# A change to a kernel

A Trainium2 kernel in Tile for eight cores. Each change is traced through the code before it is run; then its result is given, and at the end why.

## The inputs

From the reference program:

~~~python
kernel_name = 'mk_conv_seq_d1_conv_nhwc256_f00ea6'
~~~

The reference program's inputs, by name, type and shape, before any split over the cores:

~~~text
x: bfloat16 [16, 64, 64, 256]
L0_conv_qkv_w: bfloat16 [256, 768]
L0_conv_qkv_b: bfloat16 [768]
L0_conv_proj_w: bfloat16 [256, 256]
L0_conv_proj_b: bfloat16 [256]
L0_conv_n1_w: bfloat16 [256]
L0_conv_n1_b: bfloat16 [256]
L0_conv_n2_w: bfloat16 [256]
L0_conv_n2_b: bfloat16 [256]
L0_conv_mlp_w1: bfloat16 [256, 512]
L0_conv_mlp_b1: bfloat16 [512]
L0_conv_mlp_w2: bfloat16 [512, 256]
L0_conv_mlp_b2: bfloat16 [256]
~~~

## The kernel

This version passes the check below.

~~~python
import numpy as np
import concourse.bass as bass
import concourse.tile as tile
from concourse import mybir
from concourse.libnrt import ArmIdentity
from concourse.kernels.custom_comms.operand import get_peer_info
BF = mybir.dt.bfloat16
F32 = mybir.dt.float32
U16 = mybir.dt.uint16
ACT = mybir.ActivationFunctionType
ALU = mybir.AluOpType
POOL = mybir.EngineType.Pool
SP = mybir.EngineType.SP
NARM = 512
Q0 = [0, 9, 18, 27, 36, 45, 54]
QN = [9, 9, 9, 9, 9, 9, 10]
K0 = [0, 8, 17, 26, 35, 44, 53]
GROUPS = [[0, 1, 2, 3], [4, 5, 6]]
STYPE = [0, 1, 1, 1, 1, 1, 2]
SCALE = 32 ** -0.5
BIG = -30000.0
def input_shard_spec():
    return {"x": (("core_a", "core_b", "hbm"), None, None, None)}
def _rel(s, i):
    return min(max(i - 1, 0), 61) - K0[s]
def _mask_tables():
    left = np.zeros((128, 128), np.float32)
    for r in range(9):
        for a in range(11):
            for b in range(11):
                if not (r <= a <= r + 2):
                    left[r, a * 11 + b] = BIG
                if not (r <= b <= r + 2):
                    left[9 + r, a * 11 + b] = BIG
    offs = {}
    cols = []
    o = 0
    for ty, s in ((0, 0), (1, 1), (2, 6)):
        for gi, g in enumerate(GROUPS):
            offs[(ty, gi)] = o
            for blk in g:
                for i in range(Q0[s], Q0[s] + QN[s]):
                    for j in range(Q0[blk], Q0[blk] + QN[blk]):
                        v = np.zeros(32, np.float32)
                        v[_rel(s, i)] = 1.0
                        v[9 + _rel(blk, j)] = 1.0
                        cols.append(v)
                        o += 1
    right = np.stack(cols, axis=1)
    l4 = np.zeros((128, 128), np.float32)
    r4 = np.zeros((128, o), np.float32)
    for g in range(4):
        l4[32 * g:32 * g + 32] = left[:32]
        r4[32 * g:32 * g + 32] = right
    return l4, r4, offs, o
def kernel(tc, ins, outs):
    nc = tc.nc
    I = {k.replace("L0_conv_", ""): v for k, v in ins.items()}
    x2d = I["x"].rearrange("b h w c -> (b h w) c")
    out2d = outs[0].rearrange("b h w c -> (b h w) c")
    l4, r4, moffs, mtot = _mask_tables()
    l4_d = nc.inline_tensor(l4, name="mask_left")
    r4_d = nc.inline_tensor(r4, name="mask_right")
    eye_d = nc.inline_tensor(np.eye(128, dtype=np.float32), name="eye128")
    log2pa = {}
    for k in range(NARM):
        a = ArmIdentity(k, n=NARM)
        log2pa[(a.node_id_4, a.logical)] = a.pa
    from contextlib import ExitStack
    es = ExitStack()
    with es:
        sb = lambda name, bufs: es.enter_context(tc.sbuf_pool(name=name, bufs=bufs))
        es.enter_context(tc.manual_schedule(engines={mybir.EngineType.Activation}))
        cp = sb("const", 1)
        xp = sb("xp", 16)
        hp = sb("hp", 3)
        h2p = sb("h2p", 4)
        qkp = sb("qkp", 2)
        wp_ = sb("wp_", 1)
        vp = sb("vp", 2)
        pp = sb("pp", 2)
        rp = sb("rp", 2)
        tp = sb("tp", 2)
        gp = sb("gp", 4)
        op = sb("op", 2)
        sp = sb("sp", 2)
        psS = es.enter_context(tc.psum_pool(name="psS", bufs=1))
        psO = es.enter_context(tc.psum_pool(name="psO", bufs=1))
        psW = es.enter_context(tc.psum_pool(name="psW", bufs=2))
        xT = [[xp.tile([128, 2, 512], BF, name=f"xT{i}_{j}", tag="xT") for j in range(8)] for i in range(2)]
        def load(img):
            for j in range(8):
                nc.sync.dma_start_transpose(xT[img][j][:], x2d[img * 4096 + j * 512: img * 4096 + (j + 1) * 512, :])
        def const(shape, dt, name):
            return cp.tile(shape, dt, name=name)
        wqkv_raw = gp.tile([128, 2, 768], BF, name="wqkv_raw", tag="G")
        w1_raw = gp.tile([128, 2, 512], BF, name="w1_raw", tag="G")
        wqkv = const([128, 2, 768], BF, "wqkv")
        wp = const([128, 2, 256], BF, "wp")
        w1 = const([128, 2, 512], BF, "w1")
        w2 = const([128, 4, 256], BF, "w2")
        vecs = const([128, 18], BF, "vecs")
        vecf = const([128, 18], F32, "vecf")
        b1c = const([128, 4], BF, "b1c")
        b2b = const([128, 2, 256], BF, "b2b")
        ident = const([128, 128], BF, "ident")
        ml = const([128, 128], BF, "ml")
        mr = const([128, mtot], BF, "mr")
        ones = const([128, 32], BF, "ones")
        qkb = const([128, 2], F32, "qkb")
        pbe = const([128, 2], F32, "pbe")
        b1e = const([128, 4], F32, "b1e")
        vbb = const([128, 2], BF, "vbb")
        SET = "natural_log_exp_and_others"
        load(0)
        nc.scalar.preload_act_table_set(SET)
        with nc.allow_non_contiguous_dma("small vectors"):
            nc.scalar.dma_start(wqkv_raw[:], I["qkv_w"].rearrange("(k p) m -> p k m", p=128))
            for nm, c, n in (("n1_w", 0, 2), ("n1_b", 2, 2), ("n2_w", 4, 2), ("n2_b", 6, 2), ("qkv_b", 8, 6), ("proj_b", 14, 2)):
                nc.scalar.dma_start(vecs[:, c:c + n], I[nm].rearrange("(m p) -> p m", p=128))
            nc.gpsimd.dma_start(ml[:], l4_d[:])
            nc.gpsimd.dma_start(mr[:], r4_d[:])
            nc.gpsimd.dma_start(ident[:], eye_d[:])
            nc.sync.dma_start(wp[:], I["proj_w"].rearrange("(k p) m -> p k m", p=128))
            nc.sync.dma_start(w1_raw[:], I["mlp_w1"].rearrange("(k p) m -> p k m", p=128))
            nc.sync.dma_start(w2[:], I["mlp_w2"].rearrange("(k p) m -> p k m", p=128))
            nc.sync.dma_start(b1c[:], I["mlp_b1"].rearrange("(m p) -> p m", p=128))
            for t in range(2):
                nc.sync.dma_start(b2b[:, t, :], I["mlp_b2"][:].partition_broadcast(128))
        load(1)
        nc.vector.memset(ones[:], 1.0)
        nc.vector.tensor_copy(vecf[:, 0:16], vecs[:, 0:16])
        for k in range(2):
            nc.vector.tensor_scalar(wqkv[:, k, :], wqkv_raw[:, k, :], vecf[:, k:k + 1], None, op0=ALU.mult)
        def fold_bias(dst, w, m, src, add):
            pb = psW.tile([128, 512], F32, name="pw", tag="w")
            for k in range(2):
                nc.tensor.matmul(pb[:, 0:1], w[:, k, m * 128:(m + 1) * 128], src[k], start=(k == 0), stop=(k == 1))
            nc.vector.tensor_tensor(dst, pb[:, 0:1], add, op=ALU.add)
        def fold1():
            n1b = [vecs[:, 2 + k:3 + k] for k in range(2)]
            for m in range(2):
                fold_bias(qkb[:, m:m + 1], wqkv_raw, m, n1b, vecf[:, 8 + m:9 + m])
            for m in range(2):
                fold_bias(vbb[:, m:m + 1], wqkv_raw, 4 + m, n1b, vecf[:, 12 + m:13 + m])
        def fold2():
            for k in range(2):
                nc.vector.tensor_scalar(w1[:, k, :], w1_raw[:, k, :], vecf[:, 4 + k:5 + k], None, op0=ALU.mult)
            for m in range(2):
                fold_bias(pbe[:, m:m + 1], wp, m, [vbb[:, k:k + 1] for k in range(2)], vecf[:, 14 + m:15 + m])
            for m in range(4):
                fold_bias(b1e[:, m:m + 1], w1_raw, m, [vecs[:, 6 + k:7 + k] for k in range(2)], b1c[:, m:m + 1])
        class Asinh:
            def __init__(self, dst, src, before=None):
                self.dst, self.src, self.before = dst, src, before
            def prep(self):
                if self.before:
                    self.before()
                self.u = tp.tile([128, 2, 512], F32, name="u", tag="u")
                nc.gpsimd.tensor_tensor(self.u[:], self.src[:], self.src[:], op=ALU.mult)
            def p1(self):
                u, x = self.u, self.src
                nc.scalar.activation(u[:], u[:], ACT.Ln, bias=1.0)
                nc.scalar.activation(u[:], u[:], ACT.Exp, scale=0.5)
                sg = tp.tile([128, 2, 512], BF, name="sg", tag="sg")
                nc.vector.tensor_scalar(sg[:].bitcast(U16), x[:].bitcast(U16), 0x7FFF, None, op0=ALU.bitwise_and)
                nc.vector.tensor_tensor(u[:], sg[:], u[:], op=ALU.add)
            def p2(self):
                u, x = self.u, self.src
                sg = tp.tile([128, 2, 512], BF, name="sg", tag="sg")
                d = self.dst
                L = tp.tile([128, 2, 512], BF, name="L", tag="L")
                nc.scalar.activation(L[:], u[:], ACT.Ln)
                nc.vector.tensor_scalar(sg[:].bitcast(U16), x[:].bitcast(U16), 0x8000, 0x3F80, op0=ALU.bitwise_and, op1=ALU.bitwise_or)
                v = lambda t: t[:].rearrange("p k (r c) -> p k r c", c=64)
                nc.gpsimd.tensor_tensor(d, v(L), v(sg), op=ALU.mult)
        big = lambda nm: hp.tile([128, 64, 2, 64], BF, name=nm, tag="h")
        h1 = [None, None]
        A = [None, None]
        H2 = {}
        G = {}
        def a1(img, j):
            return Asinh(h1[img][:, 8 * j:8 * j + 8].rearrange("p r k c -> p k r c"), xT[img][j])
        def proj(img, j):
            for m in range(2):
                ps = psW.tile([128, 512], F32, name="pw", tag="w")
                for hh in range(2):
                    nc.tensor.matmul(ps[:].rearrange("p (r c) -> p r c", c=64), wp[:, hh, m * 128:(m + 1) * 128],
                                     A[img][:, 8 * j:8 * j + 8, hh, :], start=(hh == 0), stop=(hh == 1))
                xt = xT[img][j]
                nc.vector.scalar_tensor_tensor(xt[:, m, :], ps[:], pbe[:, m:m + 1], xt[:, m, :], op0=ALU.add, op1=ALU.add)
        def a2(img, j):
            H2[img, j] = h = h2p.tile([128, 2, 512], BF, name=f"h2_{img}_{j}", tag="h2")
            return Asinh(h[:].rearrange("p k (r c) -> p k r c", c=64), xT[img][j], before=lambda: proj(img, j))
        def qkv(img, s):
            hv = h1[img]
            Kt = qkp.tile([128, 2, 7, 121], BF, name="Kt", tag="K")
            Qt = qkp.tile([128, 2, 640], BF, name="Qt", tag="Q")
            Vt = vp.tile([128, 7, 256], BF, name="Vt", tag="V")
            Wt = wp_.tile([128, 2, 7, 121], BF, name="Wt", tag="W")
            work = []
            def window(b):
                nc.gpsimd.tensor_copy(Wt[:, :, b, :].rearrange("p k (r c) -> p k r c", c=11),
                                      hv[:, K0[s]:K0[s] + 11, :, K0[b]:K0[b] + 11].rearrange("p r k c -> p k r c"))
            def kproj(hh, b0, nb):
                ps = psW.tile([128, 512], F32, name="pw", tag="w")
                for k in range(2):
                    nc.tensor.matmul(ps[:, :nb * 121], wqkv[:, k, (2 + hh) * 128:(3 + hh) * 128],
                                     Wt[:, k, b0:b0 + nb, :].rearrange("p b t -> p (b t)"), start=(k == 0), stop=(k == 1))
                nc.vector.tensor_copy(Kt[:, hh, b0:b0 + nb, :].rearrange("p b t -> p (b t)"), ps[:, :nb * 121])
            def qproj(hh, r0, nr):
                ps = psW.tile([128, 512], F32, name="pw", tag="w")
                for k in range(2):
                    nc.tensor.matmul(ps[:, :nr * 64].rearrange("p (r c) -> p r c", c=64), wqkv[:, k, hh * 128:(hh + 1) * 128],
                                     hv[:, Q0[s] + r0:Q0[s] + r0 + nr, k, :], start=(k == 0), stop=(k == 1))
                nc.vector.tensor_scalar(Qt[:, hh, r0 * 64:(r0 + nr) * 64], ps[:, :nr * 64], qkb[:, hh:hh + 1], None, op0=ALU.add)
            def vproj(b0, nb):
                ps = psW.tile([128, 512], F32, name="pw", tag="w")
                for b in range(nb):
                    for k in range(2):
                        nc.tensor.matmul(ps[:121, b * 256:(b + 1) * 256], Wt[:, k, b0 + b, :], wqkv[:, k, 512:768], start=(k == 0), stop=(k == 1))
                nc.vector.tensor_copy(Vt[:121, b0:b0 + nb, :], ps[:121, :nb * 256].rearrange("p (b c) -> p b c", b=nb))
            def w4():
                for b in range(7):
                    window(b)
            n2 = QN[s] - 5
            work = [w4,
                    lambda: (qproj(0, 0, 5), qproj(0, 5, n2)),
                    lambda: (kproj(0, 0, 4), kproj(0, 4, 3)),
                    lambda: (vproj(0, 2), vproj(2, 2)),
                    lambda: (vproj(4, 2), vproj(6, 1)),
                    lambda: (qproj(1, 0, 5), qproj(1, 5, n2)),
                    lambda: (kproj(1, 0, 4), kproj(1, 4, 3))]
            return (Qt, Kt, Vt), work
        class HG:
            def __init__(self, img, s, gi, hh, QKV):
                self.img, self.s, self.gi, self.hh = img, s, gi, hh
                self.Qt, self.Kt, self.Vt = QKV
                self.grp = GROUPS[gi]
                self.nr = QN[s]
                self.offs = {}
                o = 0
                for b in self.grp:
                    self.offs[b] = o
                    o += self.nr * QN[b]
                self.n = o
            def scores(self):
                n, nr, hh, offs = self.n, self.nr, self.hh, self.offs
                mo = moffs[(STYPE[self.s], self.gi)]
                Qv = self.Qt[:].rearrange("p h (r c) -> p h r c", c=64)
                self.S = S = psS.tile([128, 4, 512], F32, name="S", tag="S")
                for g in range(4):
                    nc.tensor.matmul(S[:121, g, :n], ml[32 * g:32 * g + 18, :121], mr[32 * g:32 * g + 18, mo:mo + n],
                                     start=True, stop=False, tile_position=(32 * g, 0))
                for b in self.grp:
                    w = QN[b]
                    for g in range(4):
                        nc.tensor.matmul(S[:121, g, offs[b]:offs[b] + nr * w],
                                         self.Kt[32 * g:32 * g + 32, hh, b, :],
                                         Qv[32 * g:32 * g + 32, hh, 0:nr, Q0[b]:Q0[b] + w],
                                         start=False, stop=(b == self.grp[-1]), tile_position=(32 * g, 0))
            def exp(self):
                n = self.n
                self.P = P = pp.tile([128, 4, 360], BF, name="P", tag="P")
                nc.scalar.activation(P[:121, :, :n], self.S[:121, :, :n], ACT.Exp, scale=SCALE)
            def pv(self):
                n, nr, hh, offs, P = self.n, self.nr, self.hh, self.offs, self.P
                self.O = O = psO.tile([128, 512], F32, name="O", tag="O")
                self.D = D = psO.tile([128, 512], F32, name="D", tag="D")
                for g in range(4):
                    nc.tensor.matmul(D[32 * g:32 * g + 32, :n], ones[:121, :32], P[:121, g, :n],
                                     start=True, stop=True, tile_position=(0, 32 * g))
                for b in self.grp:
                    w = QN[b]
                    for g in range(4):
                        nc.tensor.matmul(O[32 * g:32 * g + 32, offs[b]:offs[b] + nr * w],
                                         self.Vt[:121, b, hh * 128 + 32 * g:hh * 128 + 32 * g + 32],
                                         P[:121, g, offs[b]:offs[b] + nr * w],
                                         start=True, stop=True, tile_position=(0, 32 * g))
            def norm(self):
                n, nr, hh, s, O = self.n, self.nr, self.hh, self.s, self.O
                r = rp.tile([128, 360], F32, name="r", tag="r")
                nc.scalar.activation(r[:, :n], self.D[:, :n], ACT.Ln)
                nc.scalar.activation(r[:, :n], r[:, :n], ACT.Exp, scale=-1.0)
                rows = A[self.img][:, Q0[s]:Q0[s] + nr, hh]
                runs = [(0, 4)] if self.gi == 0 else [(4, 2), (6, 1)]
                for b0, nb in runs:
                    w, lo = QN[b0], self.offs[b0]
                    hi = lo + nb * nr * w
                    src = lambda t: t[:, lo:hi].rearrange("p (b r c) -> p b r c", b=nb, c=w)
                    nc.vector.tensor_tensor(rows[:, :, Q0[b0]:Q0[b0] + nb * w].rearrange("p r (b c) -> p b r c", c=w),
                                            src(O), src(r), op=ALU.mult)
        def mlp1(img, j):
            g = gp.tile([128, 4, 512], BF, name="G", tag="G")
            S = psS.tile([128, 4, 512], F32, name="S", tag="S")
            h2 = H2[img, j]
            for m in range(4):
                for k in range(2):
                    nc.tensor.matmul(S[:, m, :], w1[:, k, m * 128:(m + 1) * 128], h2[:, k, :], start=(k == 0), stop=(k == 1))
                nc.scalar.activation(g[:, m, :], S[:, m, :], ACT.Gelu, bias=b1e[:, m:m + 1])
            G[img, j] = g
        def gelu_batch(img, js):
            nc.scalar.preload_act_table_set("gelu_and_others")
            for j in js:
                mlp1(img, j)
            nc.scalar.preload_act_table_set(SET)
        def mlp2(img, j, i):
            g, xt = G[img, j], xT[img][j]
            ps = psW.tile([128, 512], F32, name="pw", tag="w")
            for t in range(2):
                for k in range(4):
                    nc.tensor.matmul(ps[:, t * 256:(t + 1) * 256], g[:, k, i * 256 + t:i * 256 + 256:2], w2[:, k, :], start=(k == 0), stop=False)
                for c in range(2):
                    nc.tensor.matmul(ps[:, t * 256 + c * 128:t * 256 + (c + 1) * 128],
                                     xt[:, c, i * 256 + t:i * 256 + 256:2], ident[:], start=False, stop=(c == 1))
            ot = op.tile([128, 512], BF, name="ot", tag="ot")
            nc.vector.tensor_tensor(ot[:], ps[:], b2b[:].rearrange("p t c -> p (t c)"), op=ALU.add)
            send(img, j * 512 + i * 256, ot)
        def send(img, tok, ot):
            st = sp.tile([128, 7, 512], BF, name="st", tag="st")
            dst = lambda q: out2d[(q * 2 + img) * 4096 + tok:(q * 2 + img) * 4096 + tok + 256, :].rearrange("(p t) c -> p (t c)", t=2)
            with tc.collective(replica_groups=[list(range(8))], shared_outs=[st[:]], sems=1, alternate_barrier_sems=True) as cc:
                sem = cc.sems[0]
                for arm in tc.SwitchCoreId([POOL, SP], n=NARM):
                    r = arm.logical % 8
                    base = arm.logical - r
                    root = log2pa[(arm.node_id_4, base)]
                    if r != 0:
                        pi = get_peer_info(arm.pa, root)
                        cc.remote_dma(st[:, r - 1, :], ot[:], remote_sem=sem, pid=pi.peer_pid,
                                      routing_id=pi.peer_routing_id, dma_engine_mask=pi.peer_dma_mask)
                    else:
                        tot = sum(bin(get_peer_info(log2pa[(arm.node_id_4, base + q)], arm.pa).peer_dma_mask).count("1") for q in range(1, 8))
                        cc.wait_entry_barrier(synchronizes=[st[:]])
                        cc.wait_inc(sem, tot, acquire=[st[:]])
                        nc.sync.dma_start(dst(0), ot[:])
                        for q in range(1, 8):
                            nc.sync.dma_start(dst(q), st[:, q - 1, :])
        class Fill:
            def __init__(self, units):
                self.todo = [*units]
                self.half = False
                self.ready = False
            def step(self):
                if not self.todo:
                    return
                unit = self.todo[0]
                if not self.half:
                    if not self.ready:
                        unit.prep()
                    unit.p1()
                    self.half = True
                    self.ready = False
                    if len(self.todo) > 1:
                        self.todo[1].prep()
                        self.ready = True
                else:
                    unit.p2()
                    self.half = False
                    self.todo.pop(0)
            def add(self, units):
                first = not self.todo
                self.todo += units
                if self.todo and not self.ready and not (self.half and len(self.todo) < 2):
                    self.todo[1 if self.half else 0].prep()
                    self.ready = True
            def drain(self, n=99):
                while self.todo and n:
                    self.step()
                    n -= 1
        fill = Fill([])
        h1[0] = big("h1_0")
        fill.add([a1(0, 0), a1(0, 1), a1(0, 2)])
        fill.drain(1)
        fold1()
        fill.drain()
        A[0] = big("A0")
        h1[1] = big("h1_1")
        units = {}
        for s in range(5):
            units[s] = [(a1, 0, s + 3)]
            units[7 + s] = [(a1, 1, s + 3)]
        units[5] = [(a1, 1, 0), (a1, 1, 1)]
        units[6] = [(a1, 1, 2)]
        units[7] += [(a2, 0, 0)]
        units[8] += [(a2, 0, 1), (a2, 0, 2)]
        units[9] += [(a2, 0, 3)]
        units[10] += [(a2, 0, 4)]
        units[11] += [(a2, 0, 5), (a2, 0, 6)]
        units[12] = [(a2, 0, 7)]
        units[13] = []
        gelu_after = {9: (0, range(0, 4)), 12: (0, range(4, 8))}
        pieces = {10: [(0, 0, 0), (0, 0, 1), (0, 1, 0)], 11: [(0, 1, 1), (0, 2, 0), (0, 2, 1)],
                  12: [(0, 3, 0), (0, 3, 1)], 13: [(0, 4, 0), (0, 4, 1), (0, 5, 0), (0, 5, 1)]}
        nxt, work = qkv(0, 0)
        for w in work:
            w()
        hgs = []
        prev = None
        cur = [HG(0, 0, gi, hh, nxt) for hh in range(2) for gi in range(2)]
        cur[0].scores()
        for g in range(14):
            img, s = divmod(g, 7)
            if g == 7:
                A[1] = big("A1")
                fold2()
            if g + 1 < 14:
                nxt, work = qkv(*divmod(g + 1, 7))
                work[0]()
                work = work[1:]
                after = [HG(*divmod(g + 1, 7), gi, hh, nxt) for hh in range(2) for gi in range(2)]
            else:
                work, after = [], []
            fill.add([f(a, b) for f, a, b in units[g]])
            steps = 2 * len(units[g])
            pcs = [*pieces.get(g, [])]
            wq = [*work]
            for i in range(4):
                hg = cur[i]
                hg.exp()
                if i < 3:
                    cur[i + 1].scores()
                elif after:
                    while wq:
                        wq.pop(0)()
                    if g not in gelu_after:
                        after[0].scores()
                if prev:
                    prev.norm()
                hg.pv()
                prev = hg
                for _ in range(2):
                    if wq and i < 3:
                        wq.pop(0)()
                if pcs:
                    mlp2(*pcs.pop(0))
                k = (steps * (i + 1)) // 4 - (steps * i) // 4
                fill.drain(k)
            cur = after
            if g in gelu_after:
                im, js = gelu_after[g]
                gelu_batch(im, js)
                after[0].scores()
        prev.norm()
        mlp2(0, 6, 0)
        mlp2(0, 6, 1)
        mlp2(0, 7, 0)
        mlp2(0, 7, 1)
        last = None
        for js in (range(0, 2), range(2, 5), range(5, 8)):
            fill.add([a2(1, j) for j in js])
            fill.drain()
            gelu_batch(1, js)
            for j in js:
                mlp2(1, j, 0)
                mlp2(1, j, 1)
~~~

## The check

Each version is built for the chip and then run in the instruction-level simulator with its race detector on. The run must end, and the outputs must be finite and agree with the reference within bounds. A version can fail by a data race, a semaphore race, a deadlock, NaN or inf, wrong values, a read of memory that it has not written, or a refusal by the build. The simulator fills memory that was never written with NaN and refuses most reads of bytes that still belong to an earlier tile. Tile gives a tile its slot at its first write; tiles of one tag take their slots in the order in which the code first writes them, while other ready work may be reordered; a deadlock over slots is found when the kernel is built. The race detector takes semaphore waits and drains, with what follows from them, as order. Queue order serves between TensorE's matmuls and transposes, except in the row-tile case below; on another engine it does not order a compute instruction's write after an earlier compute instruction's read, whatever the distance. It also counts as data races, when nothing orders them, two engines on one PSUM bank and 32-partition quadrant, reads included; two matmuls from different row tiles of one tiling mode into one bank and quadrant; and two Pool instructions in which different Q7 cores both read or both write the same 16 partitions, the cores being counted from each operand's start partition. A wait on an engine's compute instruction covers its earlier compute instructions. Most reads of SBUF or PSUM bytes last written under another tensor's name are refused, padding included.

## Change 1, to the kernel above

~~~diff
--- before.py
+++ after.py
@@ -70,13 +70,13 @@
     es = ExitStack()
     with es:
         sb = lambda name, bufs: es.enter_context(tc.sbuf_pool(name=name, bufs=bufs))
-        es.enter_context(tc.manual_schedule(engines={mybir.EngineType.Activation}))
+        es.enter_context(tc.manual_schedule(engines={mybir.EngineType.Activation, mybir.EngineType.PE}))
         cp = sb("const", 1)
         xp = sb("xp", 16)
         hp = sb("hp", 3)
         h2p = sb("h2p", 4)
         qkp = sb("qkp", 2)
-        wp_ = sb("wp_", 1)
+        wp_ = sb("wp_", 2)
         vp = sb("vp", 2)
         pp = sb("pp", 2)
         rp = sb("rp", 2)
@@ -87,6 +87,7 @@
         psS = es.enter_context(tc.psum_pool(name="psS", bufs=1))
         psO = es.enter_context(tc.psum_pool(name="psO", bufs=1))
         psW = es.enter_context(tc.psum_pool(name="psW", bufs=2))
+        S = psS.tile([128, 4, 512], F32, name="S", tag="S")
         xT = [[xp.tile([128, 2, 512], BF, name=f"xT{i}_{j}", tag="xT") for j in range(8)] for i in range(2)]
         def load(img):
             for j in range(8):
@@ -112,14 +113,24 @@
         b1e = const([128, 4], F32, "b1e")
         vbb = const([128, 2], BF, "vbb")
         SET = "natural_log_exp_and_others"
-        load(0)
+        def load(img, js):
+            for j in js:
+                nc.sync.dma_start_transpose(xT[img][j][:], x2d[img * 4096 + j * 512: img * 4096 + (j + 1) * 512, :])
+        load(0, range(2))
         nc.scalar.preload_act_table_set(SET)
         with nc.allow_non_contiguous_dma("small vectors"):
-            nc.scalar.dma_start(wqkv_raw[:], I["qkv_w"].rearrange("(k p) m -> p k m", p=128))
-            for nm, c, n in (("n1_w", 0, 2), ("n1_b", 2, 2), ("n2_w", 4, 2), ("n2_b", 6, 2), ("qkv_b", 8, 6), ("proj_b", 14, 2)):
-                nc.scalar.dma_start(vecs[:, c:c + n], I[nm].rearrange("(m p) -> p m", p=128))
+            vec = lambda nm, c, n: nc.gpsimd.dma_start(vecs[:, c:c + n], I[nm].rearrange("(m p) -> p m", p=128))
+            nc.sync.dma_start(wqkv_raw[:], I["qkv_w"].rearrange("(k p) m -> p k m", p=128))
+            vec("n1_w", 0, 2)
+            vec("n1_b", 2, 2)
+            vec("qkv_b", 8, 6)
+            load(0, range(2, 4))
             nc.gpsimd.dma_start(ml[:], l4_d[:])
             nc.gpsimd.dma_start(mr[:], r4_d[:])
+            load(0, range(4, 8))
+            vec("n2_w", 4, 2)
+            vec("n2_b", 6, 2)
+            vec("proj_b", 14, 2)
             nc.gpsimd.dma_start(ident[:], eye_d[:])
             nc.sync.dma_start(wp[:], I["proj_w"].rearrange("(k p) m -> p k m", p=128))
             nc.sync.dma_start(w1_raw[:], I["mlp_w1"].rearrange("(k p) m -> p k m", p=128))
@@ -127,11 +138,13 @@
             nc.sync.dma_start(b1c[:], I["mlp_b1"].rearrange("(m p) -> p m", p=128))
             for t in range(2):
                 nc.sync.dma_start(b2b[:, t, :], I["mlp_b2"][:].partition_broadcast(128))
-        load(1)
+        load(1, range(8))
         nc.vector.memset(ones[:], 1.0)
-        nc.vector.tensor_copy(vecf[:, 0:16], vecs[:, 0:16])
-        for k in range(2):
-            nc.vector.tensor_scalar(wqkv[:, k, :], wqkv_raw[:, k, :], vecf[:, k:k + 1], None, op0=ALU.mult)
+        def fold0():
+            nc.vector.tensor_copy(vecf[:, 0:4], vecs[:, 0:4])
+            nc.vector.tensor_copy(vecf[:, 8:14], vecs[:, 8:14])
+            for k in range(2):
+                nc.vector.tensor_scalar(wqkv[:, k, :], wqkv_raw[:, k, :], vecf[:, k:k + 1], None, op0=ALU.mult)
         def fold_bias(dst, w, m, src, add):
             pb = psW.tile([128, 512], F32, name="pw", tag="w")
             for k in range(2):
@@ -144,6 +157,8 @@
             for m in range(2):
                 fold_bias(vbb[:, m:m + 1], wqkv_raw, 4 + m, n1b, vecf[:, 12 + m:13 + m])
         def fold2():
+            nc.vector.tensor_copy(vecf[:, 4:8], vecs[:, 4:8])
+            nc.vector.tensor_copy(vecf[:, 14:16], vecs[:, 14:16])
             for k in range(2):
                 nc.vector.tensor_scalar(w1[:, k, :], w1_raw[:, k, :], vecf[:, 4 + k:5 + k], None, op0=ALU.mult)
             for m in range(2):
@@ -151,13 +166,14 @@
             for m in range(4):
                 fold_bias(b1e[:, m:m + 1], w1_raw, m, [vecs[:, 6 + k:7 + k] for k in range(2)], b1c[:, m:m + 1])
         class Asinh:
-            def __init__(self, dst, src, before=None):
+            def __init__(self, dst, src, before=None, eng=None):
                 self.dst, self.src, self.before = dst, src, before
+                self.eng = eng or nc.gpsimd
             def prep(self):
                 if self.before:
                     self.before()
                 self.u = tp.tile([128, 2, 512], F32, name="u", tag="u")
-                nc.gpsimd.tensor_tensor(self.u[:], self.src[:], self.src[:], op=ALU.mult)
+                self.eng.tensor_tensor(self.u[:], self.src[:], self.src[:], op=ALU.mult)
             def p1(self):
                 u, x = self.u, self.src
                 nc.scalar.activation(u[:], u[:], ACT.Ln, bias=1.0)
@@ -173,14 +189,14 @@
                 nc.scalar.activation(L[:], u[:], ACT.Ln)
                 nc.vector.tensor_scalar(sg[:].bitcast(U16), x[:].bitcast(U16), 0x8000, 0x3F80, op0=ALU.bitwise_and, op1=ALU.bitwise_or)
                 v = lambda t: t[:].rearrange("p k (r c) -> p k r c", c=64)
-                nc.gpsimd.tensor_tensor(d, v(L), v(sg), op=ALU.mult)
+                self.eng.tensor_tensor(d, v(L), v(sg), op=ALU.mult)
         big = lambda nm: hp.tile([128, 64, 2, 64], BF, name=nm, tag="h")
         h1 = [None, None]
         A = [None, None]
         H2 = {}
         G = {}
-        def a1(img, j):
-            return Asinh(h1[img][:, 8 * j:8 * j + 8].rearrange("p r k c -> p k r c"), xT[img][j])
+        def a1(img, j, eng=None):
+            return Asinh(h1[img][:, 8 * j:8 * j + 8].rearrange("p r k c -> p k r c"), xT[img][j], eng=eng)
         def proj(img, j):
             for m in range(2):
                 ps = psW.tile([128, 512], F32, name="pw", tag="w")
@@ -226,10 +242,10 @@
             n2 = QN[s] - 5
             work = [w4,
                     lambda: (qproj(0, 0, 5), qproj(0, 5, n2)),
+                    lambda: (qproj(1, 0, 5), qproj(1, 5, n2)),
                     lambda: (kproj(0, 0, 4), kproj(0, 4, 3)),
                     lambda: (vproj(0, 2), vproj(2, 2)),
                     lambda: (vproj(4, 2), vproj(6, 1)),
-                    lambda: (qproj(1, 0, 5), qproj(1, 5, n2)),
                     lambda: (kproj(1, 0, 4), kproj(1, 4, 3))]
             return (Qt, Kt, Vt), work
         class HG:
@@ -248,7 +264,6 @@
                 n, nr, hh, offs = self.n, self.nr, self.hh, self.offs
                 mo = moffs[(STYPE[self.s], self.gi)]
                 Qv = self.Qt[:].rearrange("p h (r c) -> p h r c", c=64)
-                self.S = S = psS.tile([128, 4, 512], F32, name="S", tag="S")
                 for g in range(4):
                     nc.tensor.matmul(S[:121, g, :n], ml[32 * g:32 * g + 18, :121], mr[32 * g:32 * g + 18, mo:mo + n],
                                      start=True, stop=False, tile_position=(32 * g, 0))
@@ -262,7 +277,7 @@
             def exp(self):
                 n = self.n
                 self.P = P = pp.tile([128, 4, 360], BF, name="P", tag="P")
-                nc.scalar.activation(P[:121, :, :n], self.S[:121, :, :n], ACT.Exp, scale=SCALE)
+                nc.scalar.activation(P[:121, :, :n], S[:121, :, :n], ACT.Exp, scale=SCALE)
             def pv(self):
                 n, nr, hh, offs, P = self.n, self.nr, self.hh, self.offs, self.P
                 self.O = O = psO.tile([128, 512], F32, name="O", tag="O")
@@ -292,7 +307,6 @@
                                             src(O), src(r), op=ALU.mult)
         def mlp1(img, j):
             g = gp.tile([128, 4, 512], BF, name="G", tag="G")
-            S = psS.tile([128, 4, 512], F32, name="S", tag="S")
             h2 = H2[img, j]
             for m in range(4):
                 for k in range(2):
@@ -370,87 +384,83 @@
                     n -= 1
         fill = Fill([])
         h1[0] = big("h1_0")
-        fill.add([a1(0, 0), a1(0, 1), a1(0, 2)])
+        fill.add([a1(0, 0, nc.vector), a1(0, 1, nc.vector)])
         fill.drain(1)
+        fold0()
         fold1()
+        fill.drain()
+        nxt, work = qkv(0, 0)
+        for w in work:
+            w()
+        fill.add([a1(0, 2, nc.vector)])
         fill.drain()
         A[0] = big("A0")
         h1[1] = big("h1_1")
-        units = {}
-        for s in range(5):
-            units[s] = [(a1, 0, s + 3)]
-            units[7 + s] = [(a1, 1, s + 3)]
-        units[5] = [(a1, 1, 0), (a1, 1, 1)]
-        units[6] = [(a1, 1, 2)]
-        units[7] += [(a2, 0, 0)]
-        units[8] += [(a2, 0, 1), (a2, 0, 2)]
-        units[9] += [(a2, 0, 3)]
-        units[10] += [(a2, 0, 4)]
-        units[11] += [(a2, 0, 5), (a2, 0, 6)]
-        units[12] = [(a2, 0, 7)]
-        units[13] = []
-        gelu_after = {9: (0, range(0, 4)), 12: (0, range(4, 8))}
-        pieces = {10: [(0, 0, 0), (0, 0, 1), (0, 1, 0)], 11: [(0, 1, 1), (0, 2, 0), (0, 2, 1)],
-                  12: [(0, 3, 0), (0, 3, 1)], 13: [(0, 4, 0), (0, 4, 1), (0, 5, 0), (0, 5, 1)]}
-        nxt, work = qkv(0, 0)
-        for w in work:
-            w()
-        hgs = []
+        units = {g: [] for g in range(14)}
+        for c in range(3, 16):
+            units[c - 3 if c < 9 else c - 4].append((a1, c // 8, c % 8))
+        for c in range(6):
+            units[1 + c].append((a2, 0, c))
+            units[8 + c].append((a2, 1, c))
+        units[7] += [(a2, 0, 6), (a2, 0, 7)]
+        gelu_after = {4: (0, range(0, 4)), 7: (0, range(4, 8)), 11: (1, range(0, 4)), 13: (1, range(4, 6))}
         prev = None
         cur = [HG(0, 0, gi, hh, nxt) for hh in range(2) for gi in range(2)]
         cur[0].scores()
+        pcs = []
         for g in range(14):
             img, s = divmod(g, 7)
+            if g == 1:
+                fold2()
             if g == 7:
                 A[1] = big("A1")
-                fold2()
             if g + 1 < 14:
                 nxt, work = qkv(*divmod(g + 1, 7))
                 work[0]()
-                work = work[1:]
+                wq = work[1:]
                 after = [HG(*divmod(g + 1, 7), gi, hh, nxt) for hh in range(2) for gi in range(2)]
             else:
-                work, after = [], []
-            fill.add([f(a, b) for f, a, b in units[g]])
-            steps = 2 * len(units[g])
-            pcs = [*pieces.get(g, [])]
-            wq = [*work]
+                wq, after = [], []
+            mine = units[g]
+            steps = 2 * len(mine)
+            quota = -(-len(pcs) // (min([b for b in gelu_after if b >= g]) - g + 1))
+            first = 0 if quota > 3 else 1
             for i in range(4):
                 hg = cur[i]
                 hg.exp()
                 if i < 3:
                     cur[i + 1].scores()
-                elif after:
-                    while wq:
-                        wq.pop(0)()
-                    if g not in gelu_after:
-                        after[0].scores()
+                elif after and g not in gelu_after:
+                    after[0].scores()
                 if prev:
                     prev.norm()
+                if i == 0:
+                    fill.add([f(a, b) for f, a, b in mine])
+                if wq:
+                    wq.pop(0)()
                 hg.pv()
                 prev = hg
-                for _ in range(2):
-                    if wq and i < 3:
-                        wq.pop(0)()
-                if pcs:
+                if wq and i < 2:
+                    wq.pop(0)()
+                if i >= first and pcs and quota > 0:
                     mlp2(*pcs.pop(0))
-                k = (steps * (i + 1)) // 4 - (steps * i) // 4
-                fill.drain(k)
+                    quota -= 1
+                fill.drain((steps * (i + 1)) // 4 - (steps * i) // 4)
             cur = after
             if g in gelu_after:
+                if g == 13:
+                    prev.norm()
+                    fill.add([a2(1, 6)])
                 im, js = gelu_after[g]
                 gelu_batch(im, js)
-                after[0].scores()
-        prev.norm()
-        mlp2(0, 6, 0)
-        mlp2(0, 6, 1)
-        mlp2(0, 7, 0)
-        mlp2(0, 7, 1)
-        last = None
-        for js in (range(0, 2), range(2, 5), range(5, 8)):
-            fill.add([a2(1, j) for j in js])
-            fill.drain()
-            gelu_batch(1, js)
-            for j in js:
-                mlp2(1, j, 0)
-                mlp2(1, j, 1)
+                pcs += [(im, j, i) for j in js for i in range(2)]
+                if after:
+                    after[0].scores()
+        fill.add([a2(1, 7)])
+        while pcs:
+            mlp2(*pcs.pop(0))
+        fill.drain()
+        gelu_batch(1, range(6, 8))
+        for j in (6, 7):
+            for i in range(2):
+                mlp2(1, j, i)
~~~

### Trace

1. The hunks, in order.
   - `manual_schedule` gains PE; the Wt pool goes from 1 to 2 buffers.
   - One `S` tile (4 banks) is made once; the per-call tiles in `scores` and `mlp1` go, and `exp` reads the shared `S`.
   - `load(img, js)` is redefined; loads are split; `wqkv_raw` moves to the SP queue and the vectors to the Pool queue.
   - The `vecf` copies and the `wqkv` scaling move into `fold0` and `fold2`.
   - `Asinh` gets `eng`; chunks 0 to 2 of image 0 use VectorE.
   - `qproj(1)` moves ahead of `kproj(0)`.
   - The driver is rewritten: `units`, `gelu_after`, `quota`, `wq`, tail.

2. Space. Wt is 2·7·121·2 = 3388 bytes, so one more buffer is small. The large pools are xT 32768, h 49152, G 16384, tp 16384 and st 14336; all pools together come to roughly 180 KB, under the limit. PSUM: S 4 banks, O and D 2, pw 2, which is 8 of 8.

3. Can the shared `S` be overwritten while read? `exp` on ScalarE reads `S[:121, :, :n]`, and the next `scores()` or `mlp1` is traced afterwards on the same tile, so Tile records write-after-read on every bank. In `mlp1` Gelu reads bank m while TensorE fills bank m+1, a different bank. `scores` uses row tile g only in bank g. Between a row-tile write and a full-array write into a bank stands a ScalarE read that waits for the first and is waited for by the second. Columns past n are never read: the mask matmul with `start=True` covers `:n` on 121 partitions, and `mlp1` covers all 512 on 128. Closed.

4. Are folded constants written before use? `fold0` copies columns 0:4 and 8:14 of `vecs`, all loaded by three `vec` calls. `fold1` uses vecf 8, 9, 12, 13 and vecs 2, 3. `fold2` copies 4:8 and 14:16, then builds `w1`, `pbe`, `b1e`. It runs at the top of g=1; the first `proj` comes from `fill.add` at g=1, i=0, and the first `mlp1` after g=4. `qkv(0, 0)` follows `fold0`. Nothing reads columns 16 and 17.

5. Do windows see written h1 rows? Before the loop, chunks 0 and 1 (rows 0 to 15) are drained, and `qkv(0, 0)` reads rows 0 to 10. Chunk 2 follows. `units`: g=0 holds chunk 3, g=1 chunk 4, g=4 chunk 7; g=5 holds (1,0) and (1,1), g=6 (1,2), g=11 (1,7).
   - At g=0 the window for s=1 reads rows 8 to 18, within chunks 0 to 2.
   - At g=5, s=6 reads 53 to 63; chunk 7 ended in g=4.
   - At g=6, image 1 s=0 reads 0 to 10; both chunks ended in g=5.
   - At g=12, s=6 reads to 63; (1,7) ended in g=11.
   
   The shares over i add up to `steps` (with `steps` = 2 they are 0, 1, 0, 1), so each group's units finish inside it.

6. Does `proj` read unwritten A rows? `a2(0, c)` is added at g=1+c after `prev.norm()` at i=0, so sections to s=c are normalised, rows to 9c+8; it needs rows to 8c+7. `a2(0,6)` and `a2(0,7)` come at g=7 after the norm of s=6, row 63. `a2(1, c)` at g=8+c is the same. `a2(1,6)` follows the explicit `prev.norm()` at g=13, and `a2(1,7)` follows that.

7. Are Q, K and V ready under the new order? Six pieces remain after `work[0]`: i=0 takes qproj(0) and qproj(1), i=1 kproj(0) and the first vproj, i=2 the second vproj, i=3 kproj(1). `after[0].scores()` at i=3 precedes kproj(1), which is suspicious. `after[0]` has hh=0 and gi=0, reading only `Qt` and `Kt` at hh=0, written by i=1. The first hh=1 reader is `cur[2].scores()` at i=1 of the next group, traced after kproj(1). Harmless.

8. Can PE's fixed order make a slot cycle? There is none if every tag has its old tile's last use traced before the new first write.
   - G, 4 slots: `wqkv_raw` ends with `fold1`, `w1_raw` with `fold2`; the batch after g=4 fills four. The 8 pieces then run with quotas 3, 3, 2 at g=5, 6, 7, emptying before the batch at 7. The next 8 run 2 each at g=8 to 11. The next 8 run 4 at g=12 (first = 0) and 4 at g=13. The last batches hold 2 and 2, with `while pcs` between.
   - h2, 4 slots: tiles 0 to 3 are consumed after g=4, 4 to 7 after g=7, image 1's 0 to 3 after g=11, 4 and 5 after g=13, then 6 and 7.
   - h, 3 slots: A1 is first written at g=7, i=1; h1_0's last reader is qproj for s=6, traced in g=5.
   - u, 2 slots: one live plus one prepared. At g=13 unit 6 is prepared and `ready` stops a second prep; the drain then prepares unit 7 after unit 6's p1.
   - O and D, 1 slot: `prev.norm()` precedes each `pv`. pw tiles are evacuated by the call that makes them.
   - Wt: the kproj(1) read at i=3 precedes the following windows.

   All waits point backwards in traced order, so no cycle appears.

9. VectorE Asinh. Is the operand legal? The output view has three free dimensions, as has the VectorE multiply in `norm` (b, r, c); two bf16 SBUF inputs both start at partition 0. The sg slot is now read in p2 by VectorE and later rewritten by VectorE. Queue order alone would not serve, but Tile tracks slot releases over all accessors and emits the waits. h1 chunks 0 to 2 by VectorE and 3 onward by Pool are disjoint, and later windows depend on both through the tile.

10. DMA. All transposes stay on the SP queue, one stream; the Trainium skill's DMA page warns of corruption only between two transposing streams and says ordinary DMAs beside one need nothing. The vector loads from Pool are plain copies, which SWDGE allows.

11. Output. Pieces cover image 0 j=0 to 7, image 1 j=0 to 5 through `pcs`, and 6 and 7 at the end: 32 sends, each after its `a2` has updated `xt`. The order is identical on every core, and `send` is untouched. At g=13 `fill` is empty before `a2(1,6)`, so H2 tiles 4 and 5 are written for the batch.

12. Weighing. No fault followed from any step. The riskiest new access is `after[0].scores()` ahead of the last kproj, closed by hh=0 being built by i=1; next is the Gelu batch reusing G slots in fixed PE order, closed by the quota counts. What remains is the scheduler's handling of a second fixed engine and the collectives' timing, for which no line shows a failure. The forecast is a pass.

Verdict before the run: it passes the check (chance of passing: 80 in 100).

### Result

The version passed the check.

## Why change 1 passed

A near version deadlocked:

~~~text
concourse.bass_interp.DeadlockException: Deadlock detected!
Tile G_9307 (needed by I-9310, InstActivation from kernel.py::314) is waiting for a slot of tag 'G' (without tag= or offset=, a tile's tag is its name) of pool 'gp' (bufs=4); all of that tag's slots are held by G_1759, G_9268, G_9281, G_9294.
If the tiles on a line above must be live at the same time, raise bufs= for their tag or give some of them another tag.
Core 0, ins I-9311, InstMatmult from kernel.py::313 deadlocked waiting for instruction I-9310, InstActivation from kernel.py::314 to complete in instruction I-9311
[cut]
~~~

From that version to this one:

~~~diff
--- before.py
+++ after.py
@@ -388,4 +388,5 @@
         fill.drain(1)
         fold0()
+        fold1()
         fill.drain()
         nxt, work = qkv(0, 0)
@@ -394,10 +395,9 @@
         fill.add([a1(0, 2, nc.vector)])
         fill.drain()
-        fold1()
         A[0] = big("A0")
         h1[1] = big("h1_1")
         units = {g: [] for g in range(14)}
         for c in range(3, 16):
-            units[c - 3].append((a1, c // 8, c % 8))
+            units[c - 3 if c < 9 else c - 4].append((a1, c // 8, c % 8))
         for c in range(6):
             units[1 + c].append((a2, 0, c))
@@ -424,5 +424,6 @@
             mine = units[g]
             steps = 2 * len(mine)
-            quota = -(-len(pcs) // 3)
+            quota = -(-len(pcs) // (min([b for b in gelu_after if b >= g]) - g + 1))
+            first = 0 if quota > 3 else 1
             for i in range(4):
                 hg = cur[i]
@@ -442,5 +443,5 @@
                 if wq and i < 2:
                     wq.pop(0)()
-                if i > 0 and quota > 0 and pcs:
+                if i >= first and pcs and quota > 0:
                     mlp2(*pcs.pop(0))
                     quota -= 1
~~~

The riskiest place is tag `G`: `gp` has four slots, and a Gelu batch of four needs all of them. With PE now in `manual_schedule`, TensorE keeps the order of the code, so every `mlp2` piece of an old tile must come before the next batch of four.

The line that secures this is `quota = -(-len(pcs) // (min([b for b in gelu_after if b >= g]) - g + 1))`. After g=4 there are 8 pieces. It gives 3, 3 and 2 at g=5, 6 and 7, so none are left for the batch after g=7. The next 8 run two a group at g=8 to 11. The 8 after that get quota 4 at g=12 and 13, and `first = 0 if quota > 3 else 1` opens the fourth place.

The near version used `-(-len(pcs) // 3)`: 3, 2 and 1. Two pieces, one tile, remained at the batch after g=7. The message fits: G_9307 waits while G_9268, G_9281 and G_9294, spaced alike, and the much older G_1759 hold the slots. Likely G_1759 is the tile of chunk 3, whose readers stand later on PE behind the stuck matmul. The slot rule comes from the check and the message, the counts from the code. The build finds this cycle, so no program reaches a chip.

The trace in hindsight. The forecast was right. Step 8 decided it: its quotas 3, 3, 2, then 2 each, then 4 and 4 recount correctly, and it tied them to PE's fixed order. Step 12 ranked this risk second, behind `after[0].scores()`.

Step 4 is false in one place: "the first `proj` comes from `fill.add` at g=1, i=0". There `add` preps a1(0,4), the first unit; `proj` is called when the following `fill.drain` runs `step`, which preps a2(0,0) as the second unit. It still follows `fold2`, so the step's conclusion stands.

The result settles, for the simulator, the doubt left in step 12 about a second engine in fixed order and about the collectives.

To carry over. When TensorE is put in a fixed order and deferred consumers are spread by a quota, run the quota group by group and check that a slot is free for each tile of the next batch before that batch's first write.
